# A change to a kernel

A Trainium2 kernel in raw Bass. Each change is traced through the code before it is run; then its result is given, and at the end why.

## The inputs

From the reference program:

~~~python
kernel_name = 'mk_conv_seq_d1_conv_nhwc768_a81cee'
_drawn_inputs = setup_inputs
def setup_inputs(seed: int = 0):
    np.random.seed(seed)
    _w = jnp.asarray
    def _rec_inputs():
        import jax
        import jax.numpy as jnp
        _gk = jax.random.key(seed)
        x = -4.65e-05 + 0.9999 * jax.random.normal(jax.random.fold_in(_gk, 1), (4, 128, 128, 768), jnp.float32)
        return x
    x = _rec_inputs()
    def _L0_conv_setup():
        import jax, jax.numpy as jnp
        import numpy as np
        B, H, W, C = (4, 128, 128, 768)
        NUM_BLOCKS = 8
        BLOCK = C // NUM_BLOCKS
        HSF = 1
        SCALE = 0.02
        LAMBD = 0.01
        HARD_FRAC = 1.0
        def softshrink(v, lambd):
            return jnp.where(v > lambd, v - lambd, jnp.where(v < -lambd, v + lambd, 0.0))
        key = jax.random.key(seed)
        ks = jax.random.split(key, 5)
        return {'x': jax.random.normal(ks[0], (B, H, W, C), dtype=jnp.float32), 'w1': SCALE * jax.random.normal(ks[1], (2, NUM_BLOCKS, BLOCK, BLOCK * HSF), dtype=jnp.float32), 'b1': SCALE * jax.random.normal(ks[2], (2, NUM_BLOCKS, BLOCK * HSF), dtype=jnp.float32), 'w2': SCALE * jax.random.normal(ks[3], (2, NUM_BLOCKS, BLOCK * HSF, BLOCK), dtype=jnp.float32), 'b2': SCALE * jax.random.normal(ks[4], (2, NUM_BLOCKS, BLOCK), dtype=jnp.float32)}
    _L0_conv_all = _L0_conv_setup()
    _L0_conv_in = {k: v for k, v in _L0_conv_all.items() if k in ('w1', 'b1', 'w2', 'b2', )}
    del _L0_conv_all
    return {
        "x": x,
        "L0_conv_w1": _L0_conv_in["w1"],
        "L0_conv_b1": _L0_conv_in["b1"],
        "L0_conv_w2": _L0_conv_in["w2"],
        "L0_conv_b2": _L0_conv_in["b2"],
    }
def setup_inputs(seed=0):
    import zlib
    import numpy as np
    out = dict(_drawn_inputs(seed))
    spreads = {}
    factors = {'L0_conv_b1': 8.0}
    for name, (base, spread) in spreads.items():
        noise = np.random.default_rng([zlib.crc32(name.encode()), seed]).standard_normal(out[name].shape)
        drawn = base * np.exp(spread * noise) if base else spread * noise
        out[name] = jnp.asarray(drawn.astype(out[name].dtype))
    for name, factor in factors.items():
        out[name] = (out[name] * factor).astype(out[name].dtype)
    return out
~~~

## The kernel

This version passes the check below. Parts that the changes do not touch are left out, as marked.

~~~python
from contextlib import ExitStack
import concourse.bass as bass
from concourse import mybir
ACT = mybir.ActivationFunctionType
ALU = mybir.AluOpType
F32 = mybir.dt.float32
F32R = mybir.dt.float32r
B, H, W, C = 4, 128, 128, 768
NB = 8
CB = C // NB
LAMBD = 0.01
HC = H // 2 + 1
HS = H // 2 - 1
HALF = 64
KW = W // 2 + 1
PAIRS = 2
STEPS = B * NB // PAIRS
BIG = 128
SMALL = 2 * CB - BIG
CUT = BIG - CB
CG = 4
LINE_SIZES = [CG] * 22 + [3, 2, 2, 1]
LINE_GROUPS = [(sum(LINE_SIZES[:i]), n) for i, n in enumerate(LINE_SIZES)]
NG = len(LINE_GROUPS)
assert sum(LINE_SIZES) == CB and NG % 2 == 0
RING = 5
def packer_a(g):
    return "act" if g < RING + 2 or g % 3 == 2 else "dve"
# ... lines 29 to 36 left out
PACKED_A = {who: upto(packer_a, NG - 1, who) for who in ("act", "dve")}
PACKED_H = {who: upto(packer_h, NG - 1, who) for who in ("act", "dve")}
MOVED = {who: [upto(lambda g, s=s: mover(s, g), NG - 1, who) for s in (0, 1)] for who in ("act", "dve")}
GROUP_PAIRS = ([[(6, 7), (8, 9), (10, 11), (12, 13)], [(0, 64), (14, 15), (16, 17), (18, 19)]]
               + [[(k + i, k + i + 1) for i in range(0, 8, 2)] for k in range(20, 60, 8)]
               + [[(60, 61), (62, 63)], [(2, 3), (4, 5)], [(1, None)]])
NU = len(GROUP_PAIRS)
EDGES = 1
PARTS = [(u, h) for u in range(NU) for h in range(-(-len(GROUP_PAIRS[u]) // 2))]
NP = len(PARTS)
LATE = 12
FOLD_ROWS = 10
FOLDS = -(-HALF // FOLD_ROWS)
FOLD_IN = {1: (0, 1, 2), 2: (3,), 3: (4,), 4: (5,), 5: (6,)}
HG = 5
NF = HC // HG
FIRST_LINES = 22
STORE_AFTER = (1, 3, 5, 7, 9, 11, 12)
LOAD_ROWS = 16
PIECES = HALF // LOAD_ROWS
STORES = 2 * len(STORE_AFTER)
COLS = {}
# ... lines 59 to 63 left out
TABLE = _at
FWD = 2 * W
MIX = {}
# ... lines 67 to 71 left out
MIXED = _at
# ... lines 73 to 93 left out
    half = np.arange(0, 65)
# ... lines 95 to 118 left out
    w1, b1, w2, b2 = (np.asarray(a, dtype=np.float32) for a in (w1, b1, w2, b2))
# ... lines 120 to 127 left out
    for lo in (0, SMALL):
# ... lines 129 to 138 left out
def build(nc, x, mix, table, out):
    with ExitStack() as ctx:
        def sb(name, shape, dt=F32):
            return ctx.enter_context(nc.sbuf_tensor(name, shape, dt))
        def sem(name):
            return ctx.enter_context(nc.semaphore(name))
        tab = sb("tab", [128, TABLE])
        xs = [sb(f"x{p}", [W, H, CB]) for p in range(PAIRS)]
        ydg = sb("ydg", [128, 128, CB])
        yedge = sb("yedge", [128, 4, CB])
        row0 = sb("row0", [128, CB])
        wts = sb("wts", [128, MIXED])
        zbig = [sb(f"zbig{j}", [128, 8 * H]) for j in range(2)]
        zhi = sb("zhi", [128, 8 * H], F32R)
        zlo = sb("zlo", [128, 8 * H], F32R)
        zsmall_hi = [sb(f"zsmall_hi{j}", [128, 4 * H], F32R) for j in range(2)]
        zsmall_lo = [sb(f"zsmall_lo{j}", [128, 4 * H], F32R) for j in range(2)]
        w1hi = sb("w1hi", [128, 3 * BIG], F32R)
        w1lo = sb("w1lo", [128, 3 * BIG], F32R)
        hbig = sb("hbig", [128, 8 * H])
        hsmall = sb("hsmall", [128, 4 * H])
        shrink_or_v = sb("shrink_or_v", [128, 3 * 4 * 2 * CB])
        biased = [shrink_or_v[:, j * 8 * CB:(j + 1) * 8 * CB] for j in range(2)]
        clamped = shrink_or_v[:, 16 * CB:24 * CB]
        ucopy = [shrink_or_v[:, j * HG * CB:(j + 1) * HG * CB].rearrange("p (h c) -> p h c", c=CB) for j in range(4)]
        edge = sb("edge", [128, 2, 2 * CB])
        ring = [sb(f"ring{j}", [128, CG, 128]) for j in range(RING)]
        ps = ctx.enter_context(nc.psum_tensor("ps", [128, 8, 512], F32))
        fwd_loaded = sem("fwd_loaded")
        table_loaded = sem("table_loaded")
# ... lines 169 to 186 left out
        zbig_ready = sem("zbig_ready")
        zsmall_hi_ready = sem("zsmall_hi_ready")
        zsmall_ready = sem("zsmall_ready")
        small_mixed = sem("small_mixed")
        big_mixed = sem("big_mixed")
# ... lines 192 to 194 left out
        zlo_ready = sem("zlo_ready")
        split_read = sem("split_read")
        hbig_ready = sem("hbig_ready")
        hsmall_ready = sem("hsmall_ready")
        hbig_read = sem("hbig_read")
        mix2_done = sem("mix2_done")
        bias_done = sem("bias_done")
        clamp_done = sem("clamp_done")
        shrunk = sem("shrunk")
        merge_done = sem("merge_done")
        merged = sem("merged")
        packed_act = sem("packed_act")
# ... lines 207 to 216 left out
        def mat(name):
            a, b = COLS[name]
            return tab[:, a:b]
        def w1_parts(t):
            return t[:, 0:BIG], t[:, BIG:2 * BIG], t[:, 2 * BIG:3 * BIG]
        def w1_sources():
            a, b = MIX["w1_small_small"][0], MIX["w1_small_big"][0]
            return (wts[:, a:a + 2 * BIG], slice(0, 2 * BIG)), (wts[:, b:b + BIG], slice(2 * BIG, 3 * BIG))
        def mix_part(name):
            a, b = MIX[name]
            return wts[:, a:b]
        Z_BANK, BIG_BANK, SMALL_BANK, OUT_BANK = 0, 1, 3, 4
        E_BANK = OUT_BANK + 1
# ... lines 230 to 258 left out
        def evens(u):
            return [a for a, _ in GROUP_PAIRS[u]]
        def odds(u):
            return [b for _, b in GROUP_PAIRS[u] if b is not None]
        def part_pairs(u, h):
            return GROUP_PAIRS[u][2 * h:2 * h + 2]
        def halves(u):
            return 2 if odds(u) else 1
        def part_at(u, h):
            return PARTS.index((u, h)) + 1
        def last_part(u):
            return part_at(u, (len(GROUP_PAIRS[u]) - 1) // 2)
        def z_bank(u, what):
            if u < 2 and what != 0:
                return OUT_BANK + 2 * u + (what == "small")
            return Z_BANK
        def out_set(u, h):
            return 1 if u == NU - 2 else h
        def out_banks(u, h):
            bank = OUT_BANK + 2 * out_set(u, h)
            return slice(bank, bank + 2)
        def set_before(u, h):
            return max([part_at(*o) for o in PARTS[:part_at(u, h) - 1] if out_set(*o) == out_set(u, h)], default=0)
        def small_rows(u):
            return BIG if odds(u) else SMALL
        def odd_rows(g):
            return max(HG * g, 1), min(HG * g + HG, H // 2)
        def mirror(t, a, b):
            return t[:, H - a:H - b:-1, :]
        with nc.Block() as block:
# ... lines 289 to 303 left out
                def step(t, last):
                    for p in range(PAIRS):
                        q = t * PAIRS + p
                        if p == PAIRS - 1 and not last:
                            sp.wait_ge(shrunk, NP * q + NP)
                            load_weights((q + 1) // B)
                        b = q % B
                        dst = out[bass.ds(b, 1), :, :, bass.ds(q // B * CB, CB)].rearrange("o h w c -> (o w) h c")
                        a = 0
                        for g in STORE_AFTER:
                            e = HG * (g + 1)
                            sp.wait_ge(y_ready, NF * q + NF + g + 1)
                            sp.dma_start(dst[:, a:e, :], xs[p][:, a:e, :]).then_inc(stored[p], 16)
                            lo, hi = H - min(e, H // 2) + 1, H - max(a, 1) + 1
                            sp.dma_start(dst[:, lo:hi, :], xs[p][:, lo:hi, :]).then_inc(stored[p], 16)
                            a = e
                        sp.wait_ge(stored[p], (t + 1) * 16 * STORES)
                        if not last:
                            load_x((q + PAIRS) // B, (q + PAIRS) % B, p)
# ... lines 323 to 326 left out
            def _(pe):
# ... lines 328 to 363 left out
                def fwd_big(q, u, h):
                    if u == EDGES and h == 0:
                        pe.wait_ge(edges_copied, q + 1)
                    if h == 0 and u in (1, 2):
                        pe.wait_ge(zbig_ready, NP * q + part_at(u - 1, 0))
                    elif h == 0 and u > 2:
                        pe.wait_ge(zsmall_ready, NU * q + u)
                    elif u > 1:
                        pe.wait_ge(zbig_ready, NP * q + part_at(u, 0))
                    pairs = part_pairs(u, h)
                    for k, kw in enumerate([a for a, _ in pairs] + [b for _, b in pairs if b is not None]):
                        t, s = spectrum(kw)
                        mm = pe.matmul(ps[:, z_bank(u, h), k * H:(k + 1) * H],
                                       t[:, s:s + 2, :].rearrange("p k c -> p (k c)")[:, 0:BIG], mat("fwd_h"),
                                       start=True, stop=True)
                    mm.then_inc(zbig_done, 1)
                def fwd_small(q, u):
                    if u > 1:
                        pe.wait_ge(zbig_ready, NP * q + last_part(u))
                    for k, pair in enumerate(GROUP_PAIRS[u]):
                        for i, kw in enumerate(pair):
                            if kw is not None:
                                t, s = spectrum(kw)
                                mm = pe.matmul(ps[i * SMALL:(i + 1) * SMALL, z_bank(u, "small"), k * H:(k + 1) * H],
                                               t[:, s + 1, CUT:CB], mat("fwd_h"), start=True, stop=True)
                    mm.then_inc(zsmall_done, 1)
                def mix1_whole(q, u):
                    pe.wait_ge(zbig_ready, NP * q + last_part(u))
                    pe.wait_ge(zhi_ready, NU * q + u + 1)
                    if u:
                        pe.wait_ge(hbig_ready, NU * q + u)
                    n = len(evens(u)) * H
                    for i in range(halves(u)):
                        cols = slice(i * n, (i + 1) * n)
                        o = ps[:, BIG_BANK + i, 0:n]
                        pe.matmul(o, w1_parts(w1lo)[1], zhi[:, cols], start=True, stop=False)
                        pe.matmul(o, w1_parts(w1hi)[1], zhi[:, cols], start=False, stop=False)
                    if u:
                        pe.wait_ge(hsmall_ready, NU * q + u)
                    pe.wait_ge(zlo_ready, NU * q + u + 1)
                    pe.wait_ge(zsmall_ready, NU * q + u + 1)
                    for i in range(halves(u)):
                        cols = slice(i * n, (i + 1) * n)
                        mm = pe.matmul(ps[:, BIG_BANK + i, 0:n], w1_parts(w1hi)[1], zlo[:, cols], start=False, stop=False)
                    mm.then_inc(split_read, 1)
                    r = small_rows(u)
                    o = ps[0:r, SMALL_BANK, 0:n]
                    hi, lo = (w1_parts(w)[0][0:r, 0:r] for w in (w1hi, w1lo))
                    zh, zl = (z[u % 2][0:r, 0:n] for z in (zsmall_hi, zsmall_lo))
                    pe.matmul(o, lo, zh, start=True, stop=False)
                    pe.matmul(o, hi, zh, start=False, stop=False)
                    pe.matmul(o, hi, zl, start=False, stop=False)
                def mix1_columns(q, u):
                    n = len(evens(u)) * H
                    for i in range(halves(u)):
                        mm = pe.matmul(ps[i * SMALL:(i + 1) * SMALL, SMALL_BANK, 0:n],
                                       mix_part("w1_big")[:, BIG:2 * CB], zbig[u % 2][:, i * n:(i + 1) * n],
                                       start=False, stop=True)
                    mm.then_inc(small_mixed, 1)
                def mix1_rows(q, u):
                    n = len(evens(u)) * H
                    hi, lo = w1_parts(w1hi)[2], w1_parts(w1lo)[2]
                    zh, zl = zsmall_hi[u % 2], zsmall_lo[u % 2]
                    for w, z, stop in ((lo, zh, False), (hi, zh, False), (hi, zl, True)):
                        for i in range(halves(u)):
                            half = slice(i * SMALL, (i + 1) * SMALL)
                            mm = pe.matmul(ps[:, BIG_BANK + i, 0:n], w[half], z[half, 0:n], start=False, stop=stop)
                    mm.then_inc(big_mixed, 1)
                def mix2_outputs(u, h):
                    for k in range(len(part_pairs(u, h))):
                        for i in range(halves(u)):
                            yield (ps[:, out_banks(u, h).start + i, k * 2 * CB:(k + 1) * 2 * CB], 2 * h + k, i, k == 0)
                def mix2_whole(q, u):
                    pe.wait_ge(hbig_ready, NU * q + u + 1)
                    n = len(evens(u))
                    for h in range(-(-n // 2)):
                        if set_before(u, h):
                            pe.wait_ge(bias_done, NP * q + set_before(u, h))
                        for o, pair, i, first in mix2_outputs(u, h):
                            k = i * n + pair
                            mm = pe.matmul(o, hbig[:, k * H:(k + 1) * H], mix_part("w2_big"),
                                           start=first, stop=False, skip_group_check=True)
                    mm.then_inc(hbig_read, 1)
                def mix2_rows(q, u):
                    pe.wait_ge(hsmall_ready, NU * q + u + 1)
                    for h in range(-(-len(evens(u)) // 2)):
                        for o, pair, i, _ in mix2_outputs(u, h):
                            half = slice(i * SMALL, (i + 1) * SMALL)
                            mm = pe.matmul(o, hsmall[half, pair * H:(pair + 1) * H], mix_part("w2_small")[half],
                                           start=False, stop=True, skip_group_check=True)
                        mm.then_inc(mix2_done, 1)
                def merge(q):
                    pe.wait_ge(shrunk, NP * q + part_at(EDGES, 0))
                    pe.wait_ge(bias_done, NP * q + part_at(NU - 3, 0))
                    o = ps[:, E_BANK, 0:2 * CB].rearrange("p (k c) -> p k c", k=2)
                    pe.matmul(o, mat("merge_even"), edge[:, :, 0:CB], start=True, stop=False)
                    pe.matmul(o, mat("merge_odd"), edge[:, :, CB:2 * CB], start=False, stop=True).then_inc(merge_done, 1)
                def keep_warm(q, n):
                    pe.wait_ge(zsmall_ready, NU * q + NU)
                    for i in range(n):
                        pe.matmul(ps[:, Z_BANK, 0:H], mat("inv_h"), mat("fwd_h"), start=True, stop=True)
# ... lines 465 to 489 left out
                with pe.Fori(0, STEPS) as t:
                    for p in range(PAIRS):
# ... lines 492 to 496 left out
                        for it in range(NU):
# ... lines 498 to 504 left out
                                mix1_whole(q, it - 1)
                            if it != 1 and (it, 1) in PARTS:
                                fwd_big(q, it, 1)
                            if it >= 2:
                                mix2_whole(q, it - 2)
                            fwd_small(q, it)
                            if it >= 1:
                                mix1_columns(q, it - 1)
                                mix1_rows(q, it - 1)
                            if it >= 2:
                                mix2_rows(q, it - 2)
                        mix2_whole(q, NU - 2)
                        mix2_rows(q, NU - 2)
                        mix1_whole(q, NU - 1)
                        mix1_columns(q, NU - 1)
                        mix1_rows(q, NU - 1)
                        merge(q)
                        mix2_whole(q, NU - 1)
                        mix2_rows(q, NU - 1)
                        keep_warm(q, 5)
# ... lines 525 to 529 left out
            def _(act):
                def pack_lines(q, p, g):
                    if g >= RING:
                        act.wait_ge(line_done, lines_before(q, 0, g - RING) + 1)
                    act.copy(*line_pack_moves(p, g)).then_inc(line_packed_act, 1)
                def pack(q, g):
# ... lines 536 to 555 left out
                def early_pack(q, g):
                    act.wait_ge(shrunk, NP * q + last_part(NU - 3))
                    act.copy(*pack_moves(g, LATE, 128)).then_inc(packed_act, 1)
                def copy_big(q, u, h):
                    act.wait_ge(zbig_done, NP * q + part_at(u, h))
                    if u >= 2:
                        act.wait_ge(big_mixed, NU * q + u - 1)
                    k, n, m = len(part_pairs(u, h)) * H, len(evens(u)) * H, halves(u)
                    dst = zbig[u % 2][:, 0:m * n].rearrange("p (i n) -> p i n", i=m)[:, :, 2 * h * H:2 * h * H + k]
                    act.copy(dst, ps[:, z_bank(u, h), 0:m * k].rearrange("p (i n) -> p i n", i=m)).then_inc(zbig_ready, 1)
                def round_big(q, u):
                    act.wait_ge(zbig_ready, NP * q + last_part(u))
                    if u:
                        act.wait_ge(split_read, NU * q + u)
                    n = halves(u) * len(evens(u)) * H
                    act.copy(zhi[:, 0:n], zbig[u % 2][:, 0:n]).then_inc(zhi_ready, 1)
                def round_small(q, u):
                    act.wait_ge(zsmall_done, NU * q + u + 1)
                    if u >= 2:
                        act.wait_ge(big_mixed, NU * q + u - 1)
                    n, r = len(GROUP_PAIRS[u]) * H, small_rows(u)
                    act.copy(zsmall_hi[u % 2][0:r, 0:n],
                             ps[0:r, z_bank(u, "small"), 0:n]).then_inc(zsmall_hi_ready, 1)
                def relu(q, u):
                    n, r, m = len(evens(u)) * H, small_rows(u), halves(u)
                    b1 = mix_part("b1")
                    act.wait_ge(big_mixed, NU * q + u + 1)
                    if u:
                        act.wait_ge(hbig_read, NU * q + u)
                    act.activation(hbig[:, 0:m * n].rearrange("p (i n) -> p i n", i=m),
                                   ps[:, BIG_BANK:BIG_BANK + m, 0:n], ACT.Relu, bias=b1[:, 0:1]).then_inc(hbig_ready, 1)
                    act.wait_ge(small_mixed, NU * q + u + 1)
                    if u:
                        act.wait_ge(mix2_done, NP * q + last_part(u - 1))
                    act.activation(hsmall[0:r, 0:n], ps[0:r, SMALL_BANK, 0:n], ACT.Relu,
                                   bias=b1[0:r, 1:2]).then_inc(hsmall_ready, 1)
                def step(t, last):
                    for p in range(PAIRS):
                        q = t * PAIRS + p
                        move_row0(q)
                        lines(q, p, 0)
                        if p == 0:
                            act.wait_ge(weights_loaded, (t + 1) * 16)
                            a, b = MIX["w1_big"][0], MIX["w2_big"][1]
                            w = wts[CB:BIG, a:b].rearrange("p (i c) -> p i c", i=2)[:, :, 0:CB]
                            act.mul(w, w, -1.0)
                            a = MIX["w1_small_big"][0]
                            w = wts[:, a:a + 2 * BIG].rearrange("p (i c) -> p i c", i=2)[:, :, 0:CB]
                            act.mul(w, w, -1.0).then_inc(signs_set, 1)
                            act.wait_ge(signs_set, t + 1)
                            for w, to in w1_sources():
                                mm = act.copy(w1hi[:, to], w)
                            mm.then_inc(w1hi_ready, 1)
                        for it in range(NU + 1):
                            if it < NU:
                                for h in range(2):
                                    if (it, h) in PARTS:
                                        copy_big(q, it, h)
                                round_big(q, it)
                                round_small(q, it)
                            if it == NU:
                                early_pack(q, 0)
                            if it >= 1:
                                relu(q, it - 1)
                        early_pack(q, 1)
                        act.wait_ge(merge_done, q + 1)
                        act.copy(ydg[:, 0:2, :].rearrange("p k c -> p (k c)"),
                                 ps[:, E_BANK, 0:2 * CB]).then_inc(merged, 1)
                        for g in range(2, RING):
                            early_pack(q, g)
                        act.wait_ge(merged, q + 1)
                        act.wait_ge(shrunk, NP * q + NP)
                        lines(q, p, 1)
                        if not (last and p == PAIRS - 1):
                            act.wait_ge(pairs_folded, FOLDS * (q + 2))
                            act.wait_ge(line_done, lines_before(q + 1, 0, 0))
                            for g in range(RING):
                                pack_lines(q + 1, 1 - p, g)
# ... lines 634 to 641 left out
            def _(dve):
# ... lines 643 to 670 left out
                def copy_edges(q):
                    for who in ("act", "dve"):
                        dve.wait_ge(line_sems[who], moved_count(q, 0, NG - 1, who))
                    dve.tensor_copy(yedge[0:HALF, 0:4:2, :], ydg[0:HALF, 0:2, :])
                    dve.tensor_copy(yedge[HALF:127, 1:4:2, :], ydg[HALF:127, 0:2, :]).then_inc(edges_copied, 1)
                def split_weights(t):
                    dve.wait_ge(w1hi_ready, t + 1)
                    for w, to in w1_sources():
                        mm = dve.tensor_tensor(w1lo[:, to], w, w1hi[:, to], ALU.subtract)
                    mm.then_inc(w1lo_ready, 1)
                def remainder(q, u):
                    dve.wait_ge(zhi_ready, NU * q + u + 1)
                    n = halves(u) * len(evens(u)) * H
                    dve.tensor_tensor(zlo[:, 0:n], zbig[u % 2][:, 0:n], zhi[:, 0:n], ALU.subtract).then_inc(zlo_ready, 1)
                    n, r = len(GROUP_PAIRS[u]) * H, small_rows(u)
                    dve.wait_ge(zsmall_hi_ready, NU * q + u + 1)
                    dve.tensor_tensor(zsmall_lo[u % 2][0:r, 0:n], ps[0:r, z_bank(u, "small"), 0:n],
                                      zsmall_hi[u % 2][0:r, 0:n], ALU.subtract).then_inc(zsmall_ready, 1)
                def shrink(q, u, h):
                    pairs, m = part_pairs(u, h), halves(u)
                    ne, at = len(pairs), part_at(u, h)
                    n = m * ne * 2 * CB
                    v, c = biased[at % 2][:, 0:n], clamped[:, 0:n]
                    def parts(t):
                        return t.rearrange("p (i k c) -> p i k c", i=m, c=2 * CB)
                    d = ps[:, out_banks(u, h), 0:ne * 2 * CB][:, 0:m].rearrange("p i (k c) -> p i k c", c=2 * CB)
                    b2 = mix_part("b2").rearrange("p (i k c) -> p i k c", i=1, k=1).broadcast_to([128, m, ne, 2 * CB])
                    dve.wait_ge(mix2_done, NP * q + at)
                    if at > 1:
                        dve.wait_ge(shrunk, NP * q + at - 1)
                    else:
                        dve.wait_ge(y_ready, NF * q + NF)
                    dve.tensor_tensor(parts(v), d, b2, ALU.add).then_inc(bias_done, 1)
                    dve.wait_ge(bias_done, NP * q + at)
                    dve.tensor_scalar(c, v, LAMBD, -LAMBD, ALU.min, ALU.max).then_inc(clamp_done, 1)
                    dve.wait_ge(clamp_done, NP * q + at)
                    first = 0
                    if (u, h) == (EDGES, 0):
                        dve.tensor_tensor(edge[:], parts(v)[:, :, 0, :], parts(c)[:, :, 0, :], ALU.subtract)
                        first = 1
                    lo = 2 * pairs[first][0]
                    dst = ydg[:, lo:lo + 2 * m * (ne - first), :].rearrange("p (k i r) c -> p i k (r c)", i=m, r=2)
                    dve.tensor_tensor(dst, parts(v)[:, :, first:ne, :], parts(c)[:, :, first:ne, :],
                                      ALU.subtract).then_inc(shrunk, 1)
                def add_halves(q, p, g):
                    a, b = odd_rows(g)
                    xm = mirror(xs[p], a, b)
# ... lines 718 to 730 left out
                def subtract(q, p, g):
                    a, b = odd_rows(g)
                    xm = mirror(xs[p], a, b)
                    dve.wait_ge(plus_ready, NF * q + g + 1)
                    dve.tensor_tensor(xm, ucopy[g % 4][:, 0:b - a, :], xm, ALU.subtract).then_inc(y_ready, 1)
# ... lines 736 to 739 left out
                def fold_in(q, t, p, it):
                    for i in FOLD_IN[it]:
                        wait_loaded(1 - p, t + 1 + p, i)
                        fold(q + 1, 1 - p, i)
                def to_mixing(q, t, p):
                    lines(q, p, 0)
                    copy_edges(q)
                    if p == 0:
                        split_weights(t)
                    remainder(q, 0)
                    remainder(q, 1)
                def step(t, last):
                    for p in range(PAIRS):
                        q = t * PAIRS + p
                        fold_next = not (last and p == PAIRS - 1)
                        if fold_next:
                            fold_in(q, t, p, 1)
                        for it in range(2, NU + 2):
                            if it < NU:
                                remainder(q, it)
                            for h in range(2):
                                if (it - 2, h) in PARTS:
                                    shrink(q, it - 2, h)
                            if it in FOLD_IN and fold_next:
                                fold_in(q, t, p, it)
                        dve.wait_ge(merged, q + 1)
                        dve.wait_ge(shrunk, NP * q + NP)
                        for g in range(RING):
                            dve.tensor_copy(*pack_moves(g, 0, LATE)).then_inc(tail_packed, 1)
                        lines(q, p, 1)
                        for g in range(NF + 2):
                            if g < NF:
                                add_halves(q, p, g)
                            if g >= 2:
                                subtract(q, p, g - 2)
                        if fold_next:
                            to_mixing(q + 1, t + p, 1 - p)
                dve.memset(yedge[:], 0.0).then_inc(cleared, 1)
                dve.memset(clamped[0:1, 0:1], 0.0).then_inc(uv_ready, NF)
                dve.memset(clamped[0:1, 1:2], 0.0).then_inc(y_ready, NF)
                dve.wait_ge(uv_ready, NF)
                dve.wait_ge(y_ready, NF)
# ... lines 782 to 790 left out
            def _(pool):
                def step(t):
                    for p in range(PAIRS):
                        q = t * PAIRS + p
                        for g in range(NF):
                            a, b = odd_rows(g)
                            pool.wait_ge(uv_ready, NF * q + NF + g + 1)
                            pool.tensor_tensor(xs[p][:, a:b, :], ucopy[g % 4][:, 0:b - a, :], mirror(xs[p], a, b),
                                               ALU.add).then_inc(plus_ready, 1)
                with pool.Fori(0, STEPS) as t:
                    step(t)
def kernel(x, L0_conv_w1, L0_conv_b1, L0_conv_w2, L0_conv_b2):
# ... lines 803 to 809 left out
    args = [nc.dram_tensor(f"in_{name}", a.shape, mybir.dt.from_np(a.dtype), kind="ExternalInput").ap()
            for name, a in arrays.items()]
    out = nc.dram_tensor("out", (B, H, W, C), F32, kind="ExternalOutput").ap()
# ... lines 813 to 816 left out
~~~

## The check

Each version is built for the chip and then run in the instruction-level simulator with its race detector on. The run must end, and the outputs must be finite and agree with the reference within bounds. A version can fail by a data race, a semaphore race, a deadlock, NaN or inf, wrong values, a read of memory that it has not written, or a refusal by the build. The simulator fills memory that was never written with NaN and refuses most reads of bytes that still belong to an earlier tile.

## Change 1, to the kernel above

~~~diff
--- before.py
+++ after.py
@@ -47,7 +47,10 @@
 LATE = 12
 FOLD_ROWS = 10
 FOLDS = -(-HALF // FOLD_ROWS)
-FOLD_IN = {1: (0, 1, 2), 2: (3,), 3: (4,), 4: (5,), 5: (6,)}
+FOLD_IN = {1: (0, 1), 2: (2,), 3: (3,), 4: (4,), 5: (5,), 6: (6,)}
+SOFT = [p for p in PARTS if len(GROUP_PAIRS[p[0]]) == 4]
+NS = len(SOFT)
+assert SOFT == PARTS[:NS]
 HG = 5
 NF = HC // HG
 FIRST_LINES = 22
@@ -142,27 +145,40 @@
             return ctx.enter_context(nc.sbuf_tensor(name, shape, dt))
         def sem(name):
             return ctx.enter_context(nc.semaphore(name))
+        minus_lambd = sb("minus_lambd", [128, 8])
+        mix_base = nc.sbuf_base
+        sb("mix_area", [128, 6 * 8 * H])
+        def at(name, i, dt=F32, half=0):
+            n = 8 * H // 2 if half else 8 * H
+            return nc.alloc_sbuf_tensor_at(name, [128, n], dt, offset=mix_base + 4 * (8 * H * i + half * 4 * H))
+        zbig = [at(f"zbig{j}", j) for j in range(2)]
+        zhi = at("zhi", 2, F32R)
+        zlo = at("zlo", 3, F32R)
+        hbig = at("hbig", 4)
+        hbig_lo = at("hbig_lo", 4, F32R)
+        hbig_hi = at("hbig_hi", 5, F32R)
+        ring = [at(f"ring{j}", j, half=1)[:].rearrange("p (c k) -> p c k", c=CG) for j in range(RING)]
+        small_base = nc.sbuf_base
+        sb("hsmall_area", [128, 4 * H])
+        hsmall = nc.alloc_sbuf_tensor_at("hsmall", [128, 4 * H], F32, offset=small_base)
+        hsmall_lo = nc.alloc_sbuf_tensor_at("hsmall_lo", [128, 4 * H], F32R, offset=small_base)
+        hsmall_hi = sb("hsmall_hi", [128, 4 * H], F32R)
         tab = sb("tab", [128, TABLE])
         xs = [sb(f"x{p}", [W, H, CB]) for p in range(PAIRS)]
         ydg = sb("ydg", [128, 128, CB])
         yedge = sb("yedge", [128, 4, CB])
         row0 = sb("row0", [128, CB])
         wts = sb("wts", [128, MIXED])
-        zbig = [sb(f"zbig{j}", [128, 8 * H]) for j in range(2)]
-        zhi = sb("zhi", [128, 8 * H], F32R)
-        zlo = sb("zlo", [128, 8 * H], F32R)
         zsmall_hi = [sb(f"zsmall_hi{j}", [128, 4 * H], F32R) for j in range(2)]
         zsmall_lo = [sb(f"zsmall_lo{j}", [128, 4 * H], F32R) for j in range(2)]
         w1hi = sb("w1hi", [128, 3 * BIG], F32R)
         w1lo = sb("w1lo", [128, 3 * BIG], F32R)
-        hbig = sb("hbig", [128, 8 * H])
-        hsmall = sb("hsmall", [128, 4 * H])
+        w2s = sb("w2s", [128, 2, 2, 2 * CB], F32R)
         shrink_or_v = sb("shrink_or_v", [128, 3 * 4 * 2 * CB])
         biased = [shrink_or_v[:, j * 8 * CB:(j + 1) * 8 * CB] for j in range(2)]
         clamped = shrink_or_v[:, 16 * CB:24 * CB]
         ucopy = [shrink_or_v[:, j * HG * CB:(j + 1) * HG * CB].rearrange("p (h c) -> p h c", c=CB) for j in range(4)]
         edge = sb("edge", [128, 2, 2 * CB])
-        ring = [sb(f"ring{j}", [128, CG, 128]) for j in range(RING)]
         ps = ctx.enter_context(nc.psum_tensor("ps", [128, 8, 512], F32))
         fwd_loaded = sem("fwd_loaded")
         table_loaded = sem("table_loaded")
@@ -196,10 +212,15 @@
         split_read = sem("split_read")
         hbig_ready = sem("hbig_ready")
         hsmall_ready = sem("hsmall_ready")
+        hbig_split = sem("hbig_split")
+        hsmall_split = sem("hsmall_split")
+        w2hi_ready = sem("w2hi_ready")
+        w2lo_ready = sem("w2lo_ready")
         hbig_read = sem("hbig_read")
         mix2_done = sem("mix2_done")
         bias_done = sem("bias_done")
         clamp_done = sem("clamp_done")
+        soft_done = sem("soft_done")
         shrunk = sem("shrunk")
         merge_done = sem("merge_done")
         merged = sem("merged")
@@ -222,6 +243,8 @@
         def w1_sources():
             a, b = MIX["w1_small_small"][0], MIX["w1_small_big"][0]
             return (wts[:, a:a + 2 * BIG], slice(0, 2 * BIG)), (wts[:, b:b + BIG], slice(2 * BIG, 3 * BIG))
+        def w2_parts(which):
+            return w2s[:, which, 0, :], w2s[:, which, 1, :]
         def mix_part(name):
             a, b = MIX[name]
             return wts[:, a:b]
@@ -429,28 +452,53 @@
                             half = slice(i * SMALL, (i + 1) * SMALL)
                             mm = pe.matmul(ps[:, BIG_BANK + i, 0:n], w[half], z[half, 0:n], start=False, stop=stop)
                     mm.then_inc(big_mixed, 1)
+                def mix1_last(q):
+                    u, n, r = NU - 1, H, SMALL
+                    pe.wait_ge(zbig_ready, NP * q + last_part(u))
+                    pe.wait_ge(zlo_ready, NU * q + u + 1)
+                    pe.wait_ge(zsmall_ready, NU * q + u + 1)
+                    o, os = ps[:, Z_BANK, 0:n], ps[0:r, Z_BANK, n:2 * n]
+                    zh, zl = zsmall_hi[u % 2][0:r, 0:n], zsmall_lo[u % 2][0:r, 0:n]
+                    hi, lo = w1_parts(w1hi), w1_parts(w1lo)
+                    pe.matmul(o, lo[1], zhi[:, 0:n], start=True, stop=False)
+                    pe.matmul(o, hi[1], zhi[:, 0:n], start=False, stop=False)
+                    pe.matmul(o, hi[1], zlo[:, 0:n], start=False, stop=False).then_inc(split_read, 1)
+                    pe.matmul(o, lo[2][0:r], zh, start=False, stop=False)
+                    pe.matmul(o, hi[2][0:r], zh, start=False, stop=False)
+                    pe.matmul(o, hi[2][0:r], zl, start=False, stop=True).then_inc(big_mixed, 1)
+                    pe.matmul(os, lo[0][0:r, 0:r], zh, start=True, stop=False)
+                    pe.matmul(os, hi[0][0:r, 0:r], zh, start=False, stop=False)
+                    pe.matmul(os, hi[0][0:r, 0:r], zl, start=False, stop=False)
+                    pe.matmul(os, mix_part("w1_big")[:, BIG:2 * CB], zbig[u % 2][:, 0:n],
+                              start=False, stop=True).then_inc(small_mixed, 1)
                 def mix2_outputs(u, h):
                     for k in range(len(part_pairs(u, h))):
                         for i in range(halves(u)):
                             yield (ps[:, out_banks(u, h).start + i, k * 2 * CB:(k + 1) * 2 * CB], 2 * h + k, i, k == 0)
                 def mix2_whole(q, u):
-                    pe.wait_ge(hbig_ready, NU * q + u + 1)
+                    pe.wait_ge(hbig_split, NU * q + u + 1)
                     n = len(evens(u))
+                    hi, lo = w2_parts(0)
                     for h in range(-(-n // 2)):
                         if set_before(u, h):
                             pe.wait_ge(bias_done, NP * q + set_before(u, h))
                         for o, pair, i, first in mix2_outputs(u, h):
-                            k = i * n + pair
-                            mm = pe.matmul(o, hbig[:, k * H:(k + 1) * H], mix_part("w2_big"),
-                                           start=first, stop=False, skip_group_check=True)
+                            cols = slice((i * n + pair) * H, (i * n + pair + 1) * H)
+                            pe.matmul(o, hbig_lo[:, cols], hi, start=first, stop=False, skip_group_check=True)
+                            pe.matmul(o, hbig_hi[:, cols], lo, start=False, stop=False, skip_group_check=True)
+                            mm = pe.matmul(o, hbig_hi[:, cols], hi, start=False, stop=False, skip_group_check=True)
                     mm.then_inc(hbig_read, 1)
                 def mix2_rows(q, u):
-                    pe.wait_ge(hsmall_ready, NU * q + u + 1)
+                    pe.wait_ge(hsmall_split, NU * q + u + 1)
+                    hi, lo = w2_parts(1)
                     for h in range(-(-len(evens(u)) // 2)):
-                        for o, pair, i, _ in mix2_outputs(u, h):
-                            half = slice(i * SMALL, (i + 1) * SMALL)
-                            mm = pe.matmul(o, hsmall[half, pair * H:(pair + 1) * H], mix_part("w2_small")[half],
-                                           start=False, stop=True, skip_group_check=True)
+                        for k in range(len(part_pairs(u, h))):
+                            outputs = [o for o in mix2_outputs(u, h) if o[1] == 2 * h + k]
+                            for z, w, stop in ((hsmall_lo, hi, False), (hsmall_hi, lo, False), (hsmall_hi, hi, True)):
+                                for o, pair, i, _ in outputs:
+                                    half, cols = slice(i * SMALL, (i + 1) * SMALL), slice(pair * H, (pair + 1) * H)
+                                    mm = pe.matmul(o, z[half, cols], w[half], start=False, stop=stop,
+                                                   skip_group_check=True)
                         mm.then_inc(mix2_done, 1)
                 def merge(q):
                     pe.wait_ge(shrunk, NP * q + part_at(EDGES, 0))
@@ -505,6 +553,8 @@
                                 mix1_whole(q, it - 1)
                             if it != 1 and (it, 1) in PARTS:
                                 fwd_big(q, it, 1)
+                            if it == 2 and p == 0:
+                                pe.wait_ge(w2lo_ready, t + 1)
                             if it >= 2:
                                 mix2_whole(q, it - 2)
                             fwd_small(q, it)
@@ -513,11 +563,9 @@
                                 mix1_rows(q, it - 1)
                             if it >= 2:
                                 mix2_rows(q, it - 2)
+                        mix1_last(q)
                         mix2_whole(q, NU - 2)
                         mix2_rows(q, NU - 2)
-                        mix1_whole(q, NU - 1)
-                        mix1_columns(q, NU - 1)
-                        mix1_rows(q, NU - 1)
                         merge(q)
                         mix2_whole(q, NU - 1)
                         mix2_rows(q, NU - 1)
@@ -579,16 +627,30 @@
                 def relu(q, u):
                     n, r, m = len(evens(u)) * H, small_rows(u), halves(u)
                     b1 = mix_part("b1")
+                    last = u == NU - 1
+                    d = ps[:, Z_BANK:Z_BANK + 1, 0:n] if last else ps[:, BIG_BANK:BIG_BANK + m, 0:n]
+                    ds = ps[0:r, Z_BANK, n:2 * n] if last else ps[0:r, SMALL_BANK, 0:n]
                     act.wait_ge(big_mixed, NU * q + u + 1)
                     if u:
                         act.wait_ge(hbig_read, NU * q + u)
-                    act.activation(hbig[:, 0:m * n].rearrange("p (i n) -> p i n", i=m),
-                                   ps[:, BIG_BANK:BIG_BANK + m, 0:n], ACT.Relu, bias=b1[:, 0:1]).then_inc(hbig_ready, 1)
+                    for h in (hbig_hi, hbig):
+                        mm = act.activation(h[:, 0:m * n].rearrange("p (i n) -> p i n", i=m), d, ACT.Relu,
+                                            bias=b1[:, 0:1])
+                    mm.then_inc(hbig_ready, 1)
                     act.wait_ge(small_mixed, NU * q + u + 1)
                     if u:
                         act.wait_ge(mix2_done, NP * q + last_part(u - 1))
-                    act.activation(hsmall[0:r, 0:n], ps[0:r, SMALL_BANK, 0:n], ACT.Relu,
-                                   bias=b1[0:r, 1:2]).then_inc(hsmall_ready, 1)
+                    for h in (hsmall_hi, hsmall):
+                        mm = act.activation(h[0:r, 0:n], ds, ACT.Relu, bias=b1[0:r, 1:2])
+                    mm.then_inc(hsmall_ready, 1)
+                def soften(q, u, h):
+                    at = part_at(u, h)
+                    n = halves(u) * len(part_pairs(u, h)) * 2 * CB
+                    act.wait_ge(bias_done, NP * q + at)
+                    if at > 1:
+                        act.wait_ge(shrunk, NP * q + at - 1)
+                    act.activation(clamped[:, 0:n], biased[at % 2][:, 0:n], ACT.Relu,
+                                   bias=minus_lambd[:, 0:1]).then_inc(soft_done, 1)
                 def step(t, last):
                     for p in range(PAIRS):
                         q = t * PAIRS + p
@@ -606,17 +668,21 @@
                             for w, to in w1_sources():
                                 mm = act.copy(w1hi[:, to], w)
                             mm.then_inc(w1hi_ready, 1)
+                            for i, name in enumerate(("w2_big", "w2_small")):
+                                mm = act.copy(w2s[:, i, 0, :], mix_part(name))
+                            mm.then_inc(w2hi_ready, 1)
                         for it in range(NU + 1):
                             if it < NU:
                                 for h in range(2):
                                     if (it, h) in PARTS:
                                         copy_big(q, it, h)
+                                    if (it - 3, h) in SOFT:
+                                        soften(q, it - 3, h)
                                 round_big(q, it)
                                 round_small(q, it)
-                            if it == NU:
-                                early_pack(q, 0)
                             if it >= 1:
                                 relu(q, it - 1)
+                        early_pack(q, 0)
                         early_pack(q, 1)
                         act.wait_ge(merge_done, q + 1)
                         act.copy(ydg[:, 0:2, :].rearrange("p k c -> p (k c)"),
@@ -678,6 +744,11 @@
                     for w, to in w1_sources():
                         mm = dve.tensor_tensor(w1lo[:, to], w, w1hi[:, to], ALU.subtract)
                     mm.then_inc(w1lo_ready, 1)
+                def split_w2(t):
+                    dve.wait_ge(w2hi_ready, t + 1)
+                    for i, name in enumerate(("w2_big", "w2_small")):
+                        mm = dve.tensor_tensor(w2s[:, i, 1, :], mix_part(name), w2s[:, i, 0, :], ALU.subtract)
+                    mm.then_inc(w2lo_ready, 1)
                 def remainder(q, u):
                     dve.wait_ge(zhi_ready, NU * q + u + 1)
                     n = halves(u) * len(evens(u)) * H
@@ -686,32 +757,44 @@
                     dve.wait_ge(zsmall_hi_ready, NU * q + u + 1)
                     dve.tensor_tensor(zsmall_lo[u % 2][0:r, 0:n], ps[0:r, z_bank(u, "small"), 0:n],
                                       zsmall_hi[u % 2][0:r, 0:n], ALU.subtract).then_inc(zsmall_ready, 1)
-                def shrink(q, u, h):
+                def part_sizes(u, h):
                     pairs, m = part_pairs(u, h), halves(u)
-                    ne, at = len(pairs), part_at(u, h)
-                    n = m * ne * 2 * CB
-                    v, c = biased[at % 2][:, 0:n], clamped[:, 0:n]
-                    def parts(t):
-                        return t.rearrange("p (i k c) -> p i k c", i=m, c=2 * CB)
+                    return pairs, m, len(pairs), m * len(pairs) * 2 * CB
+                def split_h(q, u):
+                    n = halves(u) * len(evens(u)) * H
+                    dve.wait_ge(hbig_ready, NU * q + u + 1)
+                    dve.tensor_tensor(hbig_lo[:, 0:n], hbig[:, 0:n], hbig_hi[:, 0:n],
+                                      ALU.subtract).then_inc(hbig_split, 1)
+                def add_bias(q, u, h):
+                    (pairs, m, ne, n), at = part_sizes(u, h), part_at(u, h)
+                    v = biased[at % 2][:, 0:n].rearrange("p (k i c) -> p i k c", i=m, c=2 * CB)
                     d = ps[:, out_banks(u, h), 0:ne * 2 * CB][:, 0:m].rearrange("p i (k c) -> p i k c", c=2 * CB)
                     b2 = mix_part("b2").rearrange("p (i k c) -> p i k c", i=1, k=1).broadcast_to([128, m, ne, 2 * CB])
                     dve.wait_ge(mix2_done, NP * q + at)
-                    if at > 1:
-                        dve.wait_ge(shrunk, NP * q + at - 1)
+                    if at > 2:
+                        dve.wait_ge(shrunk, NP * q + at - 2)
                     else:
                         dve.wait_ge(y_ready, NF * q + NF)
-                    dve.tensor_tensor(parts(v), d, b2, ALU.add).then_inc(bias_done, 1)
-                    dve.wait_ge(bias_done, NP * q + at)
-                    dve.tensor_scalar(c, v, LAMBD, -LAMBD, ALU.min, ALU.max).then_inc(clamp_done, 1)
-                    dve.wait_ge(clamp_done, NP * q + at)
-                    first = 0
-                    if (u, h) == (EDGES, 0):
-                        dve.tensor_tensor(edge[:], parts(v)[:, :, 0, :], parts(c)[:, :, 0, :], ALU.subtract)
-                        first = 1
-                    lo = 2 * pairs[first][0]
-                    dst = ydg[:, lo:lo + 2 * m * (ne - first), :].rearrange("p (k i r) c -> p i k (r c)", i=m, r=2)
-                    dve.tensor_tensor(dst, parts(v)[:, :, first:ne, :], parts(c)[:, :, first:ne, :],
-                                      ALU.subtract).then_inc(shrunk, 1)
+                    dve.tensor_tensor(v, d, b2, ALU.add).then_inc(bias_done, 1)
+                def shrink(q, u, h):
+                    (pairs, m, ne, n), at = part_sizes(u, h), part_at(u, h)
+                    v, c = biased[at % 2][:, 0:n], clamped[:, 0:n]
+                    first = 1 if (u, h) == (EDGES, 0) else 0
+                    lo, cut = 2 * pairs[first][0], first * m * 2 * CB
+                    dst = ydg[:, lo:lo + 2 * m * (ne - first), :].rearrange("p k c -> p (k c)")
+                    if (u, h) in SOFT:
+                        dve.wait_ge(soft_done, NS * q + at)
+                        if first:
+                            dve.scalar_tensor_tensor(edge[:].rearrange("p i c -> p (i c)"), v[:, 0:cut], LAMBD,
+                                                     c[:, 0:cut], ALU.add, ALU.min)
+                        dve.scalar_tensor_tensor(dst, v[:, cut:n], LAMBD, c[:, cut:n], ALU.add,
+                                                 ALU.min).then_inc(shrunk, 1)
+                    else:
+                        dve.wait_ge(bias_done, NP * q + at)
+                        dve.wait_ge(shrunk, NP * q + at - 1)
+                        dve.tensor_scalar(c, v, LAMBD, -LAMBD, ALU.min, ALU.max).then_inc(clamp_done, 1)
+                        dve.wait_ge(clamp_done, (NP - NS) * q + at - NS)
+                        dve.tensor_tensor(dst, v, c, ALU.subtract).then_inc(shrunk, 1)
                 def add_halves(q, p, g):
                     a, b = odd_rows(g)
                     xm = mirror(xs[p], a, b)
@@ -748,20 +831,30 @@
                         split_weights(t)
                     remainder(q, 0)
                     remainder(q, 1)
+                    if p == 0:
+                        split_w2(t)
                 def step(t, last):
                     for p in range(PAIRS):
                         q = t * PAIRS + p
                         fold_next = not (last and p == PAIRS - 1)
                         if fold_next:
                             fold_in(q, t, p, 1)
+                        split_h(q, 0)
                         for it in range(2, NU + 2):
                             if it < NU:
                                 remainder(q, it)
+                            if it == NU:
+                                split_h(q, it - 1)
                             for h in range(2):
                                 if (it - 2, h) in PARTS:
-                                    shrink(q, it - 2, h)
+                                    add_bias(q, it - 2, h)
+                            if it < NU:
+                                split_h(q, it - 1)
+                            shrink(q, it - 2, 0)
                             if it in FOLD_IN and fold_next:
                                 fold_in(q, t, p, it)
+                            if (it - 2, 1) in PARTS:
+                                shrink(q, it - 2, 1)
                         dve.wait_ge(merged, q + 1)
                         dve.wait_ge(shrunk, NP * q + NP)
                         for g in range(RING):
@@ -774,6 +867,7 @@
                                 subtract(q, p, g - 2)
                         if fold_next:
                             to_mixing(q + 1, t + p, 1 - p)
+                dve.memset(minus_lambd[:], -LAMBD)
                 dve.memset(yedge[:], 0.0).then_inc(cleared, 1)
                 dve.memset(clamped[0:1, 0:1], 0.0).then_inc(uv_ready, NF)
                 dve.memset(clamped[0:1, 1:2], 0.0).then_inc(y_ready, NF)
@@ -792,6 +886,11 @@
                 def step(t):
                     for p in range(PAIRS):
                         q = t * PAIRS + p
+                        for u in range(NU):
+                            n, r = len(evens(u)) * H, small_rows(u)
+                            pool.wait_ge(hsmall_ready, NU * q + u + 1)
+                            pool.tensor_tensor(hsmall_lo[0:r, 0:n], hsmall[0:r, 0:n], hsmall_hi[0:r, 0:n],
+                                               ALU.subtract).then_inc(hsmall_split, 1)
                         for g in range(NF):
                             a, b = odd_rows(g)
                             pool.wait_ge(uv_ready, NF * q + NF + g + 1)
~~~

### Trace

1. Hunks in order.
- `FOLD_IN` now runs to key 6. `SOFT`, `NS` and an assert are added.
- `mix_area` (6 × 4 KiB) holds zbig0/1, zhi, zlo, hbig/hbig_lo and hbig_hi, with `ring[j]` in the upper half of slot j. `hsmall` and `hsmall_lo` share bytes. `hsmall_hi`, `w2s` and `minus_lambd` are new.
- New semaphores: `hbig_split`, `hsmall_split`, `w2hi_ready`, `w2lo_ready`, `soft_done`.
- PE: `mix1_last` uses Z_BANK columns 0:128 and 128:256; mix2 becomes three F32R products; a wait on `w2lo_ready` is added; `mix1_last` moves ahead of `mix2_whole(q, NU - 2)`.
- ACT: `relu` writes a hi copy and a full copy; `soften` and the w2 copies are added; `early_pack(q, 0)` moves after the last relu.
- DVE: `split_w2`, `split_h`, `add_bias`, a new `shrink`, and a memset.
- Pool: the hsmall subtraction.

2. Constants. GROUP_PAIRS has 2+5+3 entries, so NU=10. Groups 0..6 have two parts and groups 7, 8, 9 one each, so NP=17. Groups 7 and 8 have two pairs. SOFT is the first 14 parts, so NS=14 and the assert holds. FOLDS=7, and the new `FOLD_IN` lists 0..6 once each at keys 1..6. DVE visits 1 and 2..11.

3. Space. Removed: zbig 8, zhi 4, zlo 4, hbig 4, hsmall 2, ring 10 KiB = 32768 B. Added: 24576 + 2048 + 2048 + 3072 (`w2s`) + 32 = 31776 B. The total shrinks by 992 B. `minus_lambd` is 32 B wide, and the base is read after it and before `mix_area`. The Trainium skill does not say how the allocator places these.

4. Does `ring` overwrite live mixing data? Ring j is columns 512:1024 of slot j. Groups 7 and 8 use 2·2·128 = 512 columns and group 9 uses 128, all in the lower half. Only groups 0..6 reach the upper half. `early_pack` waits `shrunk, NP * q + last_part(NU - 3)` = part 15, group 7, whose mix2 follows every group-6 matmul. The PE page states that matmuls complete in program order. DVE's `split_h(6)` also precedes that point. Closed.

5. The reverse: `copy_big(q,0,0)` writes zbig0 columns 512:768, which is ring 0. It waits `zbig_done`. Line groups cover channels (`sum(LINE_SIZES) == CB`) while `fwd_big` contracts across channels, so every line group must precede it. The PE line code is left out; its matmuls reading the ring come earlier on the same in-order queue. zhi, zlo and hbig writes follow in that chain.

6. hbig. Relu u writes hbig_hi, then hbig, after `hbig_read, NU * q + u`, so mix2_whole(u-1) has read both. The increment is on the second activation of a strict FIFO engine. `split_h` waits `hbig_ready` and subtracts in place with identical addresses. PE waits `hbig_split`. For u=0, `big_mixed` of the new image follows all older matmuls. Every one of u=0..9 is split: 0 before the loop, 1..8 at it=2..9, 9 at it=10.

7. hsmall. ACT writes both copies after `mix2_done` of the previous group, Pool subtracts after `hsmall_ready`, PE waits `hsmall_split`. Rows 0:r match on all three (128; 64 for group 9). Pool touches SBUF only, and each core reads its own partitions. Closed.

8. `mix1_last` in Z_BANK. Earlier readers of the bank: copy_big(9) by `zbig_ready`; round_small(9) and remainder(9) by `zsmall_ready`. The removed waits on `hbig_ready` and `hsmall_ready` guarded BIG_BANK and SMALL_BANK, which it does not write. The second `start=True` clears bits, not data, and the first group had its stop already.

9. Suspicion: `big_mixed` is incremented before the four `os` matmuls, and ACT reads columns 0:128 of the same bank. The PSUM page calls PE write against ACT read in one bank × quadrant a collision, even at disjoint columns. But relu(9) also waits `hbig_read, NU * q + u` = 9, produced by mix2_whole(8), which is issued after `mix1_last`. All `os` writes have finished by then. The second operand of the pair, keep_warm, follows `hsmall_split` 10, so ACT's reads are over. This is closed by the order of `mix1_last(q)` before `mix2_whole(q, NU - 2)`.

10. w2. ACT copies w2 after `signs_set`; DVE subtracts after `w2hi_ready`; PE waits `w2lo_ready` at it=2, p=0. Reload: SP waits `shrunk` NP·q+NP at p=1, after all ACT and DVE reads and the mix2 of that image. The next hi copy waits `weights_loaded`, hence that point. The initial `to_mixing` call is among left-out lines.

11. mix2 accumulation. In each bank, only the first product of k=0 has `start`; k=1's first product finds bits clear and overwrites, the next two add. The rows come later with start=False. Row halves i=0 and i=1 go to different banks. The products lo·hi, hi·lo, hi·hi are all F32R pairs.

12. Soft shrink. `soften` gives relu(v−λ); DVE gives min(v+λ, that): v>λ gives v−λ; |v|≤λ gives 0; below −λ gives v+λ. Correct. Layout is now (k i c): part (1,0) has cut=2·192=384, the edge pair in (i c) order; dst starts at row 28 with 4 rows, 384 values. Group 9: lo=2, 192 values. `minus_lambd` is set by DVE before any `bias_done`, on which ACT waits.

13. Buffer reuse. `add_bias` at part `at` overwrites `biased[at % 2]` after `shrunk` at−2, which for a part in SOFT followed `soft_done` at−2. For at 1, 2 it waits `y_ready`, covering ucopy. `clamped` is overwritten after `shrunk` at−1. Counts: `soft_done` 14q+at; `clamp_done` 3q+at−14, so 1, 2, 3 for parts 15..17.

14. Deadlock, first trip: DVE it=2 runs remainder(2), add_bias parts 1, 2, split_h(1) (from ACT it=2), then shrink(0,0) waits soft_done 1. ACT it=3 reaches it after copy_big(3,0); PE's fwd_big(3,0) needs zsmall_ready 3, which is remainder(2), already done. soften(0,1) needs copy_big(3,1), behind mix1_whole(2): hbig_ready 2, hsmall_ready 2 and zlo_ready 3 all exist. No cycle.

15. Last trips: soften(6,·) sits in ACT it=9; copy_big(9,0) needs zsmall_ready 9 = remainder(8), first in DVE it=8. The middle trips repeat step 14. Then split_h(9) needs relu(9), mix2_whole(8), `hbig_split` 9 from DVE it=9 and bias_done 14. merge needs shrunk 3 and bias_done 15. mix2(9) then releases add_bias part 17.

16. Weighing: no fault was found on any path. The riskiest new access is ACT's Z_BANK read beside the `os` matmuls, closed by `act.wait_ge(hbig_read, NU * q + u)` with the new PE order. Remaining doubt is the builder's handling of overlaid allocations and left-out code. The forecast is a pass.

Verdict before the run: it passes the check (chance of passing: 83 in 100).

### Result

The version passed the check. It also gave the right result on a Trainium2 chip.

## Why change 1 passed

A near version failed with a data race:

~~~text
PsumBankConflict: PSUM bank conflict (core 0): Activation READ(ps) and the earlier PE WRITE(ps) both use PSUM bank 1, partitions 0-31, and nothing orders them: the earlier instruction is PE instruction #838 and engine Activation is only synchronized with PE instructions through #824.
Prior Instruction I-1609 :  PE Matmult out=[dt.float32@ps_set+768:[[4096, 128], [1, 128]]] in=[dt.float32r@zhi_51_set:[[1024, 128], [1, 128]], dt.float32r@w1hi_set+128:[[384, 128], [1, 128]]] start_tensor_calc=False stop_tensor_calc=False tile_size=(128, 128) tile_position=(0, 0) 
[cut]
~~~

From that version to this one (the hunks that bear on the fault; 3 others are left out):

~~~diff
--- before.py
+++ after.py
@@ -303,6 +303,4 @@
         def set_before(u, h):
             return max([part_at(*o) for o in PARTS[:part_at(u, h) - 1] if out_set(*o) == out_set(u, h)], default=0)
-        def mix1_at(u):
-            return 2 * H if u == NU - 1 else 0
         def small_rows(u):
             return BIG if odds(u) else SMALL
@@ -416,13 +414,13 @@
                     pe.wait_ge(zbig_ready, NP * q + last_part(u))
                     pe.wait_ge(zhi_ready, NU * q + u + 1)
-                    if u and u != NU - 1:
+                    if u:
                         pe.wait_ge(hbig_ready, NU * q + u)
-                    n, f = len(evens(u)) * H, mix1_at(u)
+                    n = len(evens(u)) * H
                     for i in range(halves(u)):
                         cols = slice(i * n, (i + 1) * n)
-                        o = ps[:, BIG_BANK + i, f:f + n]
+                        o = ps[:, BIG_BANK + i, 0:n]
                         pe.matmul(o, w1_parts(w1lo)[1], zhi[:, cols], start=True, stop=False)
                         pe.matmul(o, w1_parts(w1hi)[1], zhi[:, cols], start=False, stop=False)
-                    if u and u != NU - 1:
+                    if u:
                         pe.wait_ge(hsmall_ready, NU * q + u)
                     pe.wait_ge(zlo_ready, NU * q + u + 1)
@@ -453,6 +451,25 @@
                         for i in range(halves(u)):
                             half = slice(i * SMALL, (i + 1) * SMALL)
-                            mm = pe.matmul(ps[:, BIG_BANK + i, f:f + n], w[half], z[half, 0:n], start=False, stop=stop)
+                            mm = pe.matmul(ps[:, BIG_BANK + i, 0:n], w[half], z[half, 0:n], start=False, stop=stop)
                     mm.then_inc(big_mixed, 1)
+                def mix1_last(q):
+                    u, n, r = NU - 1, H, SMALL
+                    pe.wait_ge(zbig_ready, NP * q + last_part(u))
+                    pe.wait_ge(zlo_ready, NU * q + u + 1)
+                    pe.wait_ge(zsmall_ready, NU * q + u + 1)
+                    o, os = ps[:, Z_BANK, 0:n], ps[0:r, Z_BANK, n:2 * n]
+                    zh, zl = zsmall_hi[u % 2][0:r, 0:n], zsmall_lo[u % 2][0:r, 0:n]
+                    hi, lo = w1_parts(w1hi), w1_parts(w1lo)
+                    pe.matmul(o, lo[1], zhi[:, 0:n], start=True, stop=False)
+                    pe.matmul(o, hi[1], zhi[:, 0:n], start=False, stop=False)
+                    pe.matmul(o, hi[1], zlo[:, 0:n], start=False, stop=False).then_inc(split_read, 1)
+                    pe.matmul(o, lo[2][0:r], zh, start=False, stop=False)
+                    pe.matmul(o, hi[2][0:r], zh, start=False, stop=False)
+                    pe.matmul(o, hi[2][0:r], zl, start=False, stop=True).then_inc(big_mixed, 1)
+                    pe.matmul(os, lo[0][0:r, 0:r], zh, start=True, stop=False)
+                    pe.matmul(os, hi[0][0:r, 0:r], zh, start=False, stop=False)
+                    pe.matmul(os, hi[0][0:r, 0:r], zl, start=False, stop=False)
+                    pe.matmul(os, mix_part("w1_big")[:, BIG:2 * CB], zbig[u % 2][:, 0:n],
+                              start=False, stop=True).then_inc(small_mixed, 1)
                 def mix2_outputs(u, h):
                     for k in range(len(part_pairs(u, h))):
@@ -547,7 +564,5 @@
                             if it >= 2:
                                 mix2_rows(q, it - 2)
-                        mix1_whole(q, NU - 1)
-                        mix1_columns(q, NU - 1)
-                        mix1_rows(q, NU - 1)
+                        mix1_last(q)
                         mix2_whole(q, NU - 2)
                         mix2_rows(q, NU - 2)
@@ -611,7 +626,9 @@
                              ps[0:r, z_bank(u, "small"), 0:n]).then_inc(zsmall_hi_ready, 1)
                 def relu(q, u):
-                    n, r, m, f = len(evens(u)) * H, small_rows(u), halves(u), mix1_at(u)
+                    n, r, m = len(evens(u)) * H, small_rows(u), halves(u)
                     b1 = mix_part("b1")
-                    d = ps[:, BIG_BANK:BIG_BANK + m, f:f + n]
+                    last = u == NU - 1
+                    d = ps[:, Z_BANK:Z_BANK + 1, 0:n] if last else ps[:, BIG_BANK:BIG_BANK + m, 0:n]
+                    ds = ps[0:r, Z_BANK, n:2 * n] if last else ps[0:r, SMALL_BANK, 0:n]
                     act.wait_ge(big_mixed, NU * q + u + 1)
                     if u:
~~~

The easiest place to break is the last group's first mix, now issued before `mix2_whole(q, NU - 2)`, while ACT may still be in relu(8).

The near version issued `mix1_whole(q, NU - 1)` there with `if u and u != NU - 1:` dropping the `hbig_ready` and `hsmall_ready` waits, and shifted its output by `2 * H` columns in the same banks. ACT runs round_big(9) before relu(8), so `zhi_ready` does not cover that read. The message shows `ps_set+768`: bank 1, column 256, `zhi` against `w1hi`, so the second matmul of that call. The message does not name the Activation READ, but of the relus, which read bank 1, relu(7) is awaited through `hbig_ready` by `mix1_whole(q, 8)` and relu(9) waits `big_mixed` 10, so it is relu(8).

The PSUM page of the Trainium skill decides: different engines collide per bank × quadrant, even at disjoint columns.

Here `mix1_last` writes `ps[:, Z_BANK, 0:n]` and `ps[0:r, Z_BANK, n:2 * n]`. Bank 0's earlier readers, copy_big(9,0), round_small(9) and remainder(9), are covered by `zbig_ready` and `zsmall_ready`. Relu(9) reads only after `act.wait_ge(hbig_read, NU * q + u)`, signalled by mix2_whole(8), issued after all of `mix1_last`.

The unchanged kernel was protected by `if u: pe.wait_ge(hbig_ready, NU * q + u)`. A chip run of the near version: not run.

The trace in hindsight. The forecast was right. Steps 8 and 9 decided it: the dropped waits guarded banks that `mix1_last` does not write, and `hbig_read` 9 follows every `os` matmul.

Step 5 is false in "`fwd_big` contracts across channels": the matmul contracts over the 128 partitions, and channels, `"p k c -> p (k c)"` cut to `0:BIG`, become output rows. Its operand still spans all 96 channels of one spectrum slice, so the order it needs remains.

The result settles step 16's doubt about overlaid allocations for this build. Steps 5 and 10 rested partly on left-out line and loading code.

To carry over. When a matmul group is moved ahead of another engine's read and its waits are dropped, check that it writes a different PSUM bank or quadrant, not merely other columns, and that the previous and next readers there are ordered by waits that remain.
